# A change to a kernel

A Trainium2 kernel in raw Bass. Each change is traced through the code before it is run; then its result is given, and at the end why.

## The inputs

From the reference program:

~~~python
kernel_name = 'mk_xattn_ffn_d1_seqx_r8_46d9ff'
~~~

The reference program's inputs, by name, type and shape:

~~~text
x: float32 [64, 64, 128]
ctx_2048: float32 [64, 64, 256]
mask_BxS2_fk1: float32 [64, 64]
L0_xattn_W_src: float32 [256, 256]
L0_xattn_b_src: float32 [256]
L0_xattn_W_tgt: float32 [128, 128]
L0_xattn_b_tgt: float32 [128]
L0_xattn_W_out: float32 [128, 256]
L0_xattn_b_out: float32 [128]
L0_ffn_w_gate: float32 [352, 128]
L0_ffn_w_up: float32 [352, 128]
L0_ffn_w_down: float32 [128, 352]
~~~

## The kernel

This version passes the check below. Parts that the changes do not touch are left out, as marked.

~~~python
from contextlib import ExitStack
# ... lines 2 to 8 stand in the diff
AX = mybir.AxisListType
P = 128
B, S, D = 64, 64, 128
C = 256
I = 352
H, HD = 8, 16
BLK = 16
TILES = 4
# ... lines 17 to 23 stand in the diff
WR = I // WP
EPS = 1e-5
U32 = mybir.dt.uint32
NO_SIGN = 0x7FFFFFFF
BIG = 1e30
# ... lines 29 to 31 left out
def past(value):
    return not isinstance(value, int) or value > 0
# ... lines 34 to 37 left out
        for par in range(2):
# ... lines 39 to 41 left out
def on(g):
    return not isinstance(g, int) or 0 <= g < NG
def xattn_ffn(nc, x, ctxT, mask, mask_rows, WsT, bs, WtT, bt, WoT, bo, wg, wu, wd, out):
    with ExitStack() as ctx:
        def sb(name, shape, dt=F32):
            return ctx.enter_context(nc.sbuf_tensor(name, shape, dt))
        def bank(name):
            return ctx.enter_context(nc.psum_tensor(name, [P, 512], F32))
        def sem(name):
# ... lines 51 to 60 stand in the diff
        wtT = sb("wtT", [P, D])
        woT = sb("woT", [P, 2, D])
        b_k, b_v, b_q = sb("b_k", [P, 1]), sb("b_v", [P, 1]), sb("b_q", [P, 1])
        b_out = sb("b_out", [P, 1, D])
        w_rows = sb("w_rows", [WP, 2 * WR, D])
        wd_rows = sb("wd_rows", [P, IP])
        guT = sb("guT", [P, 2, I])
        wdT = sb("wdT", [P, 3, D])
        x_all = sb("x_all", [P, NG * TILES, D])
        xq_all = sb("xq_all", [P, NG * TILES, D])
# ... lines 71 to 91 stand in the diff
        xn2 = sb("xn2", [P, TILES * NB_X, BLK])
        am2, sc2, rc2, iv2 = (sb(n, [P, TILES * NB_X]) for n in ("am2", "sc2", "rc2", "iv2"))
        y2, m2, r2 = (sb(n, [P, TILES * NB_X, BLK]) for n in ("y2", "m2", "r2"))
        xqs = [sb(f"xqs{s}", [P, TILES, D]) for s in range(2)]
        xqT = [sb(f"xqT{s}", [P, GT]) for s in range(2)]
# ... lines 97 to 106 left out
        hT = [sb(f"hT{i}", [P, 3, P]) for i in range(2)]
        y_out = [sb(f"y_out{s}", [P, TILES, D]) for s in range(2)]
# ... lines 109 to 131 stand in the diff
        pe_T, pe_gu, pe_hT, pe_dn = (sem(n) for n in ("pe_T", "pe_gu", "pe_hT", "pe_dn"))
        xqT_sb, sg_ok, h_ok, amh_ok, sch_ok, rch_ok, ivh_ok, yh_ok = (
            sem(n) for n in ("xqT_sb", "sg_ok", "h_ok", "amh_ok", "sch_ok", "rch_ok", "ivh_ok", "yh_ok"))
        a2_ok, ah_ok = sem("a2_ok"), sem("ah_ok")
        mh_ok, uh_ok, rh_ok, hq_ok, hT_sb, yo_ok = (
            sem(n) for n in ("mh_ok", "uh_ok", "rh_ok", "hq_ok", "hT_sb", "yo_ok"))
# ... lines 138 to 145 left out
        def _(sp):
            def load(h, par):
                g, s = h * 2 + par, par
                if past(g - 1):
                    sp.wait_ge(xn_ok, g - 1)
                    sp.sem_inc(held["sp"], 1)
                sp.dma_start(x_all[:, tiles(g), :], x_tiles[:, tiles(g), :]).then_inc(ld_x[s], 16)
                if past(g - 1):
                    sp.wait_ge(pe_v, g - 1)
                    sp.sem_inc(held["sp"], 1)
                if past(g - 1):
                    sp.wait_ge(pe_k, g - 1)
                    sp.sem_inc(held["sp"], 1)
                sp.dma_start(cT[s][:, :, :], cT_halves[:, :, bass.ds(g * GT, GT)]).then_inc(ld_c[s], 16)
                if past(g - 1):
                    sp.wait_ge(qm_ok, g - 1)
                    sp.sem_inc(held["sp"], 1)
                if past(g - 1):
                    sp.wait_ge(nm_ok, g - 1)
                    sp.sem_inc(held["sp"], 1)
# ... lines 166 to 202 stand in the diff
                sp.sem_inc(out_d[s], 16)
            load(0, 0)
            ld(wsT[:, :, :], WsT.rearrange("(c p) o -> p c o", p=P), ld_w)
            ld(wtT[:, :], WtT, ld_w)
            ld(b_k[:, :], bs[0:D, :], ld_w)
            ld(b_v[:, :], bs[D:2 * D, :], ld_w)
# ... lines 209 to 214 left out
            sp.wait_ge(k_zero, 2)
            sp.sem_inc(held["sp"], 1)
            def attn_step(h, par):
                g1 = h * 2 + par
# ... lines 219 to 225 stand in the diff
                attn_step(0, k)
            with sp.Fori(1, NG // 2 - 1) as h:
                for par in range(2):
                    attn_step(h, par)
            for k in range(NG - 2, NG):
                attn_step(k // 2, k % 2)
            def xq_load(h, par):
                g, s = h * 2 + par, par
                sp.wait_ge(xq_ok, g + 2)
                sp.sem_inc(held["sp"], 1)
                if past(g - 1):
                    sp.wait_ge(pe_T, g - 1)
                    sp.sem_inc(held["sp"], 1)
                sp.dma_start(xqs[s][:, :, :], xq_all[:, tiles(g), :]).then_inc(ld_q[s], 16)
            def store(h, par):
                g, s = h * 2 + par, par
                sp.wait_ge(yo_ok, g + 1)
                sp.sem_inc(held["sp"], 1)
                sp.dma_start(out_tiles[:, tiles(g), :], y_out[s][:, :, :]).then_inc(out_d[s], 16)
# ... lines 245 to 250 left out
            for par in range(2):
                store(NG // 2 - 1, par)
            for s in range(2):
                sp.wait_ge(out_d[s], 16 * (NG // 2) + 16)
        @block.gpsimd
        def _(pool):
# ... lines 257 to 281 stand in the diff
                pool.wait_ge(var_sem, g + 1)
                nc.gpsimd.tensor_tensor(res[:, :], var[:, :], minus_half[:, :], ALU.pow).then_inc(ok, 1)
            def s0(h, par):
                g, s = h * 2 + par, par
# ... lines 286 to 296 stand in the diff
                nc.gpsimd.tensor_tensor(xs, xs, b_out[:, :, :].to_broadcast([P, TILES, D]), ALU.add).then_inc(xb_ok, 1)
            def s3(g):
                rstd(var2, ve2, rstd2, rs2, g)
                pool.wait_ge(iv2_ok, g + 1)
                if past(g):
                    pool.wait_ge(r2_ok, g + 1)
                nc.gpsimd.tensor_tensor(y2[:, :, :], xn2[:, :, :],
                                        iv2[:, :].unsqueeze(2).to_broadcast([P, TILES * NB_X, BLK]),
                                        ALU.mult).then_inc(y2_ok, 1)
                pool.wait_ge(r2_ok, g + 2)
                nc.gpsimd.tensor_tensor(xq_all[:, tiles(g), :].rearrange("p t (n k) -> p (t n) k", k=BLK),
# ... lines 308 to 320 stand in the diff
                for par in range(2):
                    attn_step(h, par)
            for k in range(NG - 2, NG + 2):
                attn_step(k // 2, k % 2)
            def y_tile(n, i):
# ... lines 326 to 328 left out
                nc.gpsimd.tensor_tensor(yh[i][:, :].rearrange("p (n k) -> p n k", k=BLK),
                                        hh[i][:, :].rearrange("p (n k) -> p n k", k=BLK),
                                        ivh[i][:, :].unsqueeze(2).to_broadcast([P, NB_H, BLK]),
                                        ALU.mult).then_inc(yh_ok, 1)
            def hq_tile(n, i):
# ... lines 334 to 336 left out
                nc.gpsimd.tensor_tensor(hq[i][:, 0:I].rearrange("p (n k) -> p n k", k=BLK),
                                        rh[i][:, :].rearrange("p (n k) -> p n k", k=BLK),
                                        sch[i][:, :].unsqueeze(2).to_broadcast([P, NB_H, BLK]),
                                        ALU.mult).then_inc(hq_ok, 1)
# ... lines 341 to 350 left out
        def _(act):
            def xnT_evac(g, s):
                act.wait_ge(pe_xnT, g + 1)
# ... lines 354 to 408 stand in the diff
            nc.scalar.copy(guT[:, 1, :], u_bank[0][:, 0:I]).then_inc(w_sb, 1)
            nc.scalar.copy(wdT[:, :, :].rearrange("p c n -> p (c n)"), ht_bank[0][:, 0:IP]).then_inc(w_sb, 1)
            def xqT_evac(g, s):
# ... lines 412 to 414 left out
                nc.scalar.copy(xqT[s][:, :], t_bank[:, :]).then_inc(xqT_sb, 1)
# ... lines 416 to 425 left out
            def hT_evac(n, i):
# ... lines 427 to 429 left out
                nc.scalar.copy(hT[i][:, :, :].rearrange("p c t -> p (c t)"), ht_bank[i][:, 0:IP]).then_inc(hT_sb, 1)
# ... lines 431 to 448 left out
            for k in range(NG - 2, NG + 1):
                ffn_step(k // 2, k % 2)
        @block.vector
        def _(dve):
# ... lines 453 to 459 stand in the diff
                    last = nc.vector.bn_stats(st[:, j, :], x_all[:, tiles(g, 1, j), :].rearrange("p a d -> p (a d)"))
                last.then_inc(ok, 1)
            def aggregate(g, st, mv, ve, st_ok, ag_ok, ok):
                dve.wait_ge(st_ok, g + 1)
                dve.sem_inc(held["dve"], 1)
                for j in range(TILES):
                    last = nc.vector.bn_aggr(mv[:, j, :], st[:, j, :])
                last.then_inc(ag_ok, 1)
                dve.wait_ge(ag_ok, g + 1)
                nc.vector.tensor_scalar(ve[:, :], mv[:, :, 1], EPS, None, ALU.add).then_inc(ok, 1)
            def normalise(g, mv, rs, rs_ok, dst, ok):
                dve.wait_ge(rs_ok, g + 1)
                for j in range(TILES):
                    last = nc.vector.tensor_scalar(dst(j), x_all[:, tiles(g, 1, j), :].rearrange("p a d -> p (a d)"),
                                                   mv[:, j, 0:1], rs[:, j:j + 1], ALU.subtract, ALU.mult)
                last.then_inc(ok, 1)
            def s0_stats(h, par):
                g = h * 2 + par
                dve.wait_ge(ld_x[par], (h + 1) * 16)
                stats(g, st1, stat1)
                aggregate(g, st1, mv1, ve1, stat1, aggr1, var1)
            def s0_apply(g):
# ... lines 482 to 504 stand in the diff
                xs = x_all[:, tiles(g), :]
                nc.vector.tensor_tensor(xs, w0[:, :].rearrange("p (t d) -> p t d", t=TILES), xs, ALU.add).then_inc(x1_ok, 1)
            def x2_add(g):
                dve.wait_ge(pe_ou, g + 2)
                dve.wait_ge(x1_ok, g + 1)
                xs = x_all[:, tiles(g), :]
# ... lines 511 to 532 stand in the diff
                normalise(g, mv2, rs2, rstd2,
                          lambda j: xn2[:, j * NB_X:(j + 1) * NB_X, :].rearrange("p n k -> p (n k)"), xn2_ok)
                dve.wait_ge(xn2_ok, g + 1)
                nc.vector.tensor_reduce(am2[:, :], xn2[:, :, :], AX.X, ALU.max,
                                        apply_absolute_value=True).then_inc(am2_ok, 1)
                dve.wait_ge(am2_ok, g + 1)
                if past(g):
                    dve.wait_ge(xq_ok, g + 1)
                nc.vector.tensor_scalar(sc2[:, :], am2[:, :], 1.0 / 6.0, 1e-12, ALU.mult, ALU.max).then_inc(sc2_ok, 1)
                dve.wait_ge(sc2_ok, g + 1)
                nc.vector.reciprocal(rc2[:, :], sc2[:, :]).then_inc(rc2_ok, 1)
                dve.wait_ge(rc2_ok, g + 1)
                nc.vector.tensor_scalar(iv2[:, :], rc2[:, :], DOWN, None, ALU.mult).then_inc(iv2_ok, 1)
            def s3_round(g):
                dve.wait_ge(y2_ok, g + 2)
                nc.vector.tensor_scalar(m2[:, :, :].bitcast(U32), y2[:, :, :].bitcast(U32), NO_SIGN, None,
                                        ALU.bitwise_and).then_inc(a2_ok, 1)
                dve.wait_ge(a2_ok, g + 1)
                nc.vector.tensor_scalar(m2[:, :, :], m2[:, :, :], FLOOR, MAGIC, ALU.max, ALU.mult).then_inc(m2_ok, 1)
                dve.wait_ge(m2_ok, g + 1)
                if past(g):
                    dve.wait_ge(xq_ok, g + 1)
                nc.vector.tensor_tensor(r2[:, :, :], y2[:, :, :], m2[:, :, :], ALU.add).then_inc(u2_ok, 1)
                dve.wait_ge(u2_ok, g + 1)
                nc.vector.tensor_tensor(r2[:, :, :], r2[:, :, :], m2[:, :, :], ALU.subtract).then_inc(r2_ok, 1)
# ... lines 558 to 562 left out
            def quantise(w, rows, nb):
# ... lines 564 to 573 left out
                link(nc.vector.tensor_tensor(a, y, m, ALU.add))
                link(nc.vector.tensor_tensor(a, a, m, ALU.subtract))
                link(nc.vector.tensor_tensor(w, a, per_block(sc), ALU.mult))
            s0_stats(0, 0)
            s0_apply(0)
            def attn_step(h, par):
# ... lines 580 to 611 stand in the diff
                aggregate(g, st2, mv2, ve2, stat2, aggr2, var2)
            for k in range(2):
# ... lines 614 to 624 left out
            def h_scale(n, i):
# ... lines 626 to 628 left out
                nc.vector.tensor_tensor(hh[i][:, :], u_bank[i][:, 0:I], sg[i][:, :], ALU.mult).then_inc(h_ok, 1)
# ... lines 630 to 635 left out
                nc.vector.tensor_scalar(sch[i][:, :], amh[:, :], 1.0 / 6.0, 1e-12,
                                        ALU.mult, ALU.max).then_inc(sch_ok, 1)
# ... lines 638 to 671 left out
        def _(pe):
            def xn_transpose(g):
                pe.wait_ge(xn_ok, g + 1)
                if past(g):
                    pe.wait_ge(x1_ok, g)
                for j in range(TILES):
                    last = nc.tensor.transpose(w0[:, j * P:(j + 1) * P], xn[:, j, :], ident[:, :])
                last.then_inc(pe_xnT, 1)
            def k_project(g, h, s):
                pe.wait_ge(ld_c[s], (h + 1) * 16)
                if past(g - 2):
                    pe.wait_ge(x2_ok, g - 2 + 1)
                for c in range(2):
                    last = nc.tensor.matmul(w1[:, :], wsT[:, c, 0:D], cT[s][:, c, :], start=(c == 0), stop=(c == 1))
                last.then_inc(pe_k, 1)
            def q_project(g, s):
                pe.wait_ge(xnT_sb, g + 1)
                nc.tensor.matmul(w0[:, :], wtT[:, :], xnT[s][:, :], start=True, stop=True).then_inc(pe_q, 1)
            def v_project(g, s):
                pe.wait_ge(qm_ok, g + 1)
                for j in range(TILES):
                    for c in range(2):
                        last = nc.tensor.matmul(w0[:, j * P:(j + 1) * P], cT[s][:, c, j * P:(j + 1) * P],
                                                wsT[:, c, D:2 * D], start=(c == 0), stop=(c == 1))
                last.then_inc(pe_v, 1)
            def out_x(g, s):
                pe.wait_ge(v_sb, g + 1)
                for j in range(TILES):
# ... lines 700 to 784 stand in the diff
                            k_project(g1, h, par)
                        if j == 1:
                            q_project(g1, par)
                        if j == 2:
# ... lines 789 to 811 stand in the diff
                last.then_inc(w_t, 1)
            for c in range(3):
                last = nc.tensor.transpose(ht_bank[0][:, c * P:(c + 1) * P], wd_rows[:, c * P:(c + 1) * P], ident[:, :])
            last.then_inc(w_t, 1)
            def xq_transpose(g, h, s):
                pe.wait_ge(ld_q[s], (h + 1) * 16)
                if past(g):
                    pe.wait_ge(xqT_sb, g)
                for j in range(TILES):
                    last = nc.tensor.transpose(t_bank[:, j * P:(j + 1) * P], xqs[s][:, j, :], ident[:, :])
                last.then_inc(pe_T, 1)
            def gate_up(g, j, s):
# ... lines 824 to 828 left out
                for c, b in enumerate((g_bank[i], u_bank[i])):
                    last = nc.tensor.matmul(b[:, 0:I], xqT[s][:, j * P:(j + 1) * P], guT[:, c, :],
                                            start=True, stop=True)
                last.then_inc(pe_gu, 1)
            def h_transpose(n, i):
# ... lines 834 to 836 left out
                for c in range(3):
                    last = nc.tensor.transpose(ht_bank[i][:, c * P:(c + 1) * P], hq[i][:, c * P:(c + 1) * P], ident[:, :])
                last.then_inc(pe_hT, 1)
            def down(n, g, j):
# ... lines 841 to 844 left out
                for c in range(3):
                    last = nc.tensor.matmul(d_bank[:, j * P:(j + 1) * P], hT[j % 2][:, c, :], wdT[:, c, :],
# ... lines 847 to 869 left out
def lagged(g, n):
    return not isinstance(g, int) or 0 <= n < NG * TILES
def kernel(x, ctx_2048, mask_BxS2_fk1, L0_xattn_W_src, L0_xattn_b_src, L0_xattn_W_tgt, L0_xattn_b_tgt,
           L0_xattn_W_out, L0_xattn_b_out, L0_ffn_w_gate, L0_ffn_w_up, L0_ffn_w_down):
    import numpy as np
# ... lines 875 to 882 stand in the diff
        "x": lay(np.asarray(x).reshape(B * S, D)),
# ... lines 884 to 893 stand in the diff
        "wu": lay(np.asarray(L0_ffn_w_up)),
        "wd": lay(np.asarray(L0_ffn_w_down)),
    }
    nc = bacc.Bacc("TRN2", target_bir_lowering=False, num_devices=1)
    args = [nc.dram_tensor(f"in_{n}", a.shape, mybir.dt.from_np(a.dtype), kind="ExternalInput").ap()
# ... lines 899 to 903 left out
~~~

## The check

Each version is built for the chip and then run in the instruction-level simulator with its race detector on. The run must end, and the outputs must be finite and agree with the reference within bounds. A version can fail by a data race, a semaphore race, a deadlock, NaN or inf, wrong values, a read of memory that it has not written, or a refusal by the build. The simulator fills memory that was never written with NaN and refuses most reads of bytes that still belong to an earlier tile.

## Change 1, to the kernel above

~~~diff
--- before.py
+++ after.py
@@ -2,7 +2,6 @@
 import concourse.bass as bass
 from concourse import mybir
 F32 = mybir.dt.float32
-F16 = mybir.dt.float16
 BF16 = mybir.dt.bfloat16
 ALU = mybir.AluOpType
 ACT = mybir.ActivationFunctionType
@@ -17,7 +16,6 @@
 GT = TILES * P
 NG = B * S // GT
 PAIRS = H // 2
-VW = HD + 1
 IP = 384
 NB_X, NB_H = D // BLK, I // BLK
 WP = 88
@@ -51,10 +49,7 @@
             return ctx.enter_context(nc.semaphore(name))
         def sems(name, n=2):
             return [sem(f"{name}{i}") for i in range(n)]
-        k_dram = [nc.dram_tensor(f"k_dram{s}", (2, 4, HD, PAIRS, GT), F16, kind="Internal").ap() for s in range(2)]
-        q_dram = [nc.dram_tensor(f"q_dram{s}", (2, 4, HD, PAIRS, GT), F16, kind="Internal").ap() for s in range(2)]
         ident = sb("ident", [P, P])
-        neg_ident = sb("neg_ident", [P, P], BF16)
         sel = sb("sel", [2, 2, S], BF16)
         minus_half = sb("minus_half", [P, TILES])
         wsT = sb("wsT", [P, 2, 2 * D])
@@ -71,21 +66,21 @@
         cT = [sb(f"cT{s}", [P, 2, GT]) for s in range(2)]
         mask_bc = [sb(f"mask_bc{s}", [P, GT]) for s in range(2)]
         mask_b = [sb(f"mask_b{s}", [2, TILES, S]) for s in range(2)]
-        neg_mask = [sb(f"neg_mask{s}", [2, TILES, 2, S], BF16) for s in range(2)]
+        neg_mask = [sb(f"neg_mask{s}", [2, TILES, S], BF16) for s in range(2)]
         st1, mv1 = sb("st1", [P, TILES, 6]), sb("mv1", [P, TILES, 2])
         ve1, rs1 = sb("ve1", [P, TILES]), sb("rs1", [P, TILES])
         xn = sb("xn", [P, TILES, D])
         xnT = [sb(f"xnT{s}", [P, GT]) for s in range(2)]
-        q_m = sb("q_m", [P, GT])
-        q_half = [sb(f"q_half{i}", [P, GT], F16) for i in range(2)]
-        k_half = [sb(f"k_half{i}", [P, GT], F16) for i in range(2)]
-        q_st = [sb(f"q_st{s}", [P, PAIRS, GT], F16) for s in range(2)]
-        k_st = [sb(f"k_st{s}", [P, PAIRS, 2, GT], F16) for s in range(2)]
-        val = [sb(f"val{s}", [P, TILES, 2, PAIRS, 2 * VW]) for s in range(2)]
-        mx = [sb(f"mx{i}", [P, H], BF16) for i in range(2)]
-        prob = [sb(f"prob{i}", [P, PAIRS, 2, S]) for i in range(2)]
+        q_m = [sb(f"q_m{s}", [P, GT]) for s in range(2)]
+        kf = [sb(f"kf{s}", [P, GT]) for s in range(2)]
+        k_bd = [sb(f"k_bd{s}", [P, H, GT]) for s in range(2)]
+        val = [sb(f"val{s}", [P, TILES, 2, PAIRS, 2 * HD]) for s in range(2)]
+        mx = [sb(f"mx{i}", [P, H]) for i in range(2)]
+        neg_mx = [sb(f"neg_mx{i}", [P, H]) for i in range(2)]
+        prob = [sb(f"prob{j}", [P, H * S]) for j in range(TILES)]
+        den = [sb(f"den{i}", [P, H]) for i in range(2)]
         rden = [sb(f"rden{i}", [P, H]) for i in range(2)]
-        upd = [sb(f"upd{s}", [P, TILES, D]) for s in range(2)]
+        probT = [sb(f"probT{i}", [P, PAIRS, P]) for i in range(2)]
         updT = sb("updT", [P, GT])
         st2, mv2 = sb("st2", [P, TILES, 6]), sb("mv2", [P, TILES, 2])
         ve2, rs2 = sb("ve2", [P, TILES]), sb("rs2", [P, TILES])
@@ -109,23 +104,21 @@
         wq_a, wq_y, wq_m = (sb(n, [P, 2 * WR * D]) for n in ("wq_a", "wq_y", "wq_m"))
         wq_sc, wq_rc = sb("wq_sc", [P, 2 * WR * NB_X]), sb("wq_rc", [P, 2 * WR * NB_X])
         banks = [bank(f"bank{i}") for i in range(8)]
-        sb_bank, st_bank, av_bank = banks[0:2], banks[2:4], banks[4:6]
+        sb_bank, pt_bank, av_bank = banks[0:2], banks[2:4], banks[4:6]
         w0, w1 = banks[6], banks[7]
         g_bank, u_bank, ht_bank, t_bank, d_bank = banks[0:2], banks[2:4], banks[4:6], banks[6], banks[7]
         held = {n: sem(f"held_{n}") for n in ("sp", "pool", "dve")}
         ld_w, ld_fw, ld_x, ld_c, ld_m = sem("ld_w"), sem("ld_fw"), sems("ld_x"), sems("ld_c"), sems("ld_m")
-        wr_q, wr_k = sems("wr_q"), sems("wr_k")
-        stk_q, stk_k, ld_q, out_d = sems("stk_q"), sems("stk_k"), sems("ld_q"), sems("out_d")
-        c_zero, c_id, k_zero, v_zero, v_one = (sem(n) for n in ("c_zero", "c_id", "k_zero", "v_zero", "v_one"))
+        mv_k, ld_q, out_d = sems("mv_k"), sems("ld_q"), sems("out_d")
+        c_zero, c_id, k_zero, v_zero = (sem(n) for n in ("c_zero", "c_id", "k_zero", "v_zero"))
         fw_zero, w_step, w_t, w_sb = (sem(n) for n in ("fw_zero", "w_step", "w_t", "w_sb"))
         pe_xnT, pe_k, pe_q, pe_v, pe_ox = (sem(n) for n in ("pe_xnT", "pe_k", "pe_q", "pe_v", "pe_ox"))
-        pe_sb, pe_st, pe_av, pe_updT, pe_ou = (sem(n) for n in ("pe_sb", "pe_st", "pe_av", "pe_updT", "pe_ou"))
+        pe_sb, pe_pt, pe_av, pe_ou = (sem(n) for n in ("pe_sb", "pe_pt", "pe_av", "pe_ou"))
         stat1, aggr1, var1, rstd1, xn_ok, xb_ok, nm_ok = (
             sem(n) for n in ("stat1", "aggr1", "var1", "rstd1", "xn_ok", "xb_ok", "nm_ok"))
-        xnT_sb, kh_ok, kl_ok, qm_ok, qh_ok, ql_ok, v_sb, x1_ok = (
-            sem(n) for n in ("xnT_sb", "kh_ok", "kl_ok", "qm_ok", "qh_ok", "ql_ok", "v_sb", "x1_ok"))
-        mx_ok, p_ok, rd_ok, upd_ok, updT_sb, x2_ok = (
-            sem(n) for n in ("mx_ok", "p_ok", "rd_ok", "upd_ok", "updT_sb", "x2_ok"))
+        xnT_sb, kf_ok, qm_ok, v_sb, x1_ok = (sem(n) for n in ("xnT_sb", "kf_ok", "qm_ok", "v_sb", "x1_ok"))
+        mx_ok, nmx_ok, p_ok, rd_ok, pn_ok, pT_sb, updT_sb, x2_ok = (
+            sem(n) for n in ("mx_ok", "nmx_ok", "p_ok", "rd_ok", "pn_ok", "pT_sb", "updT_sb", "x2_ok"))
         stat2, aggr2, var2, rstd2, xn2_ok, am2_ok, sc2_ok, rc2_ok, iv2_ok, y2_ok, m2_ok, u2_ok, r2_ok, xq_ok = (
             sem(n) for n in ("stat2", "aggr2", "var2", "rstd2", "xn2_ok", "am2_ok", "sc2_ok", "rc2_ok",
                              "iv2_ok", "y2_ok", "m2_ok", "u2_ok", "r2_ok", "xq_ok"))
@@ -166,37 +159,15 @@
                 sp.dma_start(mask_bc[s][:, :],
                              mask_rows[:, bass.ds(g * GT, GT)].to_broadcast([P, GT])).then_inc(ld_m[s], 16)
                 sp.dma_start(mask_b[s][:, :, :], mask_tiles[:, tiles(g), :]).then_inc(ld_m[s], 16)
-            def stack(h, par):
+            def spread_k(h, par):
                 g, s = h * 2 + par, par
-                k_view = k_dram[s].rearrange("e (a b) d p t -> e (d p) b a t", a=2)
-                q_view = q_dram[s].rearrange("e (a b) d p t -> e (d p) a b t", a=2)
-                sp.wait_ge(kh_ok, g + 1)
-                sp.sem_inc(held["sp"], 1)
-                sp.wait_ge(kl_ok, g + 1)
-                sp.sem_inc(held["sp"], 1)
-                for e in range(2):
-                    for i in range(2):
-                        sp.dma_start(k_view[e, :, i], k_half[i][64 * e:64 * e + 64, :].unsqueeze(1).to_broadcast(
-                            [64, 2, GT])).then_inc(wr_k[s], 16)
-                sp.wait_ge(wr_k[s], 16 * 4 * (h + 1))
+                sp.wait_ge(kf_ok, g + 1)
                 sp.sem_inc(held["sp"], 1)
                 if past((g - 1) * TILES):
-                    sp.wait_ge(pe_st, (g - 1) * TILES)
+                    sp.wait_ge(pe_sb, (g - 1) * TILES)
                     sp.sem_inc(held["sp"], 1)
-                for e in range(2):
-                    sp.dma_start(k_st[s][64 * e:64 * e + 64, :, e, :],
-                                 k_dram[s][e].rearrange("i d p t -> (i d) p t")).then_inc(stk_k[s], 16)
-                sp.wait_ge(qh_ok, g + 1)
-                sp.sem_inc(held["sp"], 1)
-                sp.wait_ge(ql_ok, g + 1)
-                sp.sem_inc(held["sp"], 1)
-                for e in range(2):
-                    for i in range(2):
-                        sp.dma_start(q_view[e, :, i], q_half[i][64 * e:64 * e + 64, :].unsqueeze(1).to_broadcast(
-                            [64, 2, GT])).then_inc(wr_q[s], 16)
-                sp.wait_ge(wr_q[s], 16 * 4 * (h + 1))
-                sp.sem_inc(held["sp"], 1)
-                sp.dma_start(q_st[s][:, :, :], q_dram[s].rearrange("e i d p t -> (e i d) p t")).then_inc(stk_q[s], 16)
+                for i in range(H):
+                    sp.dma_start(k_bd[s][HD * i:HD * (i + 1), i, :], kf[s][HD * i:HD * (i + 1), :]).then_inc(mv_k[s], 16)
             def ld(dst, src, s):
                 sp.dma_start(dst, src).then_inc(s, 16)
             for s in range(2):
@@ -219,7 +190,7 @@
                 if on(g1):
                     if not isinstance(g1, int) or g1 + 1 < NG:
                         load_next(h, par)
-                    stack(h, par)
+                    spread_k(h, par)
             def load_next(h, par):
                 load(h + par, 1 - par)
             for k in range(2):
@@ -257,25 +228,15 @@
             pool.sem_inc(y2_ok, 1)
             pool.sem_inc(xq_ok, 1)
             nc.gpsimd.memset(ident[:, :], 0.0).then_inc(c_zero, 1)
-            nc.gpsimd.memset(neg_ident[:, :], 0.0).then_inc(c_zero, 1)
             nc.gpsimd.memset(sel[:, :, :], 0.0).then_inc(c_zero, 1)
             nc.gpsimd.memset(minus_half[:, :], -0.5).then_inc(c_zero, 1)
-            pool.wait_ge(c_zero, 4)
+            pool.wait_ge(c_zero, 3)
             nc.gpsimd.affine_select(out=ident[:, :], in_=ident[:, :], compare_op=ALU.not_equal, fill=1.0,
-                                    base=0, pattern=[[-1, P]], channel_multiplier=1).then_inc(c_id, 1)
-            nc.gpsimd.affine_select(out=neg_ident[:, :], in_=neg_ident[:, :], compare_op=ALU.not_equal, fill=-1.0,
                                     base=0, pattern=[[-1, P]], channel_multiplier=1).then_inc(c_id, 1)
             nc.gpsimd.affine_select(out=sel[:, :, :], in_=sel[:, :, :], compare_op=ALU.not_equal, fill=1.0,
                                     base=0, pattern=[[-1, 2], [0, S]], channel_multiplier=1).then_inc(c_id, 1)
             for s in range(2):
                 nc.gpsimd.memset(val[s][:, :, :, :, :], 0.0).then_inc(v_zero, 1)
-            pool.wait_ge(v_zero, 2)
-            for s in range(2):
-                for e in range(2):
-                    c = e * VW + HD
-                    nc.gpsimd.memset(val[s][64 * e:64 * e + 64, :, :, :, c:c + 1].rearrange(
-                        "r t b p c -> r (t b) (p c)"), 1.0).then_inc(v_one, 1)
-                    pool.wait_ge(v_one, 2 * s + e + 1)
             for i in range(2):
                 nc.gpsimd.memset(hq[i][:, I:IP], 0.0).then_inc(fw_zero, 1)
             def rstd(var_sem, var, ok, res, g):
@@ -286,11 +247,10 @@
                 rstd(var1, ve1, rstd1, rs1, g)
                 pool.wait_ge(ld_m[s], (h + 1) * 32)
                 if past((g - 1) * TILES):
-                    pool.wait_ge(pe_st, (g - 1) * TILES)
+                    pool.wait_ge(pe_sb, (g - 1) * TILES)
                 pool.sem_inc(held["pool"], 1)
-                nc.gpsimd.tensor_scalar(neg_mask[s][:, :, :, :],
-                                        mask_b[s][:, :, :].unsqueeze(2).to_broadcast([2, TILES, 2, S]),
-                                        BIG, -BIG, ALU.mult, ALU.add).then_inc(nm_ok, 1)
+                nc.gpsimd.tensor_scalar(neg_mask[s][:, :, :], mask_b[s][:, :, :], BIG, -BIG,
+                                        ALU.mult, ALU.add).then_inc(nm_ok, 1)
                 pool.wait_ge(ld_w, 16 * 7)
                 pool.wait_ge(xn_ok, g + 1)
                 xs = x_all[:, tiles(g), :]
@@ -308,13 +268,22 @@
                                         r2[:, :, :],
                                         sc2[:, :].unsqueeze(2).to_broadcast([P, TILES * NB_X, BLK]),
                                         ALU.mult).then_inc(xq_ok, 1)
+            def normalise_probs(n, j):
+                pool.wait_ge(rd_ok, n + 1)
+                p3 = prob[j][:, :].rearrange("p (h s) -> p h s", h=H)
+                nc.gpsimd.tensor_tensor(p3, p3, rden[j % 2][:, :].unsqueeze(2).to_broadcast([P, H, S]),
+                                        ALU.mult).then_inc(pn_ok, 1)
             s0(0, 0)
             def attn_step(h, par):
                 g1 = h * 2 + par
-                if on(g1 + 1):
-                    s0(h + par, 1 - par)
-                if on(g1 - 2):
-                    s3(g1 - 2)
+                g2, g3 = g1 - 1, g1 - 2
+                for j in range(TILES):
+                    if lagged(g2, g2 * TILES + j - 1):
+                        normalise_probs(g2 * TILES + j - 1, (j - 1) % TILES)
+                    if j == 0 and on(g1 + 1):
+                        s0(h + par, 1 - par)
+                    if j == 3 and on(g3):
+                        s3(g3)
             for k in range(2):
                 attn_step(0, k)
             with pool.Fori(1, NG // 2 - 1) as h:
@@ -354,55 +323,54 @@
                 if past(g - 1):
                     act.wait_ge(pe_ox, g - 1)
                 nc.scalar.copy(xnT[s][:, :], w0[:, :]).then_inc(xnT_sb, 1)
-            def k_high(g, h, s):
+            def k_evac(g, h, s):
                 act.wait_ge(pe_k, g + 1)
-                if past(g):
-                    act.wait_ge(wr_k[1 - s], 16 * 4 * (h + s))
-                nc.scalar.activation(k_half[0][:, :], w1[:, :], ACT.Identity, bias=b_k[:, 0:1]).then_inc(kh_ok, 1)
-            def q_high(g, h, s):
-                act.wait_ge(qm_ok, g + 1)
-                if past(g):
-                    act.wait_ge(wr_q[1 - s], 16 * 4 * (h + s))
-                nc.scalar.copy(q_half[0][:, :], q_m[:, :]).then_inc(qh_ok, 1)
+                if past(h):
+                    act.wait_ge(mv_k[s], 16 * H * h)
+                nc.scalar.activation(kf[s][:, :], w1[:, :], ACT.Identity, bias=b_k[:, 0:1]).then_inc(kf_ok, 1)
             def v_evac(g, s):
                 act.wait_ge(pe_v, g + 1)
                 if past((g - 1) * TILES):
                     act.wait_ge(pe_av, (g - 1) * TILES)
-                act.wait_ge(v_one, 4)
+                act.wait_ge(v_zero, 2)
                 vp = w0[:, :].rearrange("r (t p e d) -> r t p e d", t=TILES, p=PAIRS, e=2)
                 for b in range(2):
                     for e in range(2):
-                        last = nc.scalar.copy(val[s][64 * e:64 * e + 64, :, b, :, VW * e:VW * e + HD],
+                        last = nc.scalar.copy(val[s][64 * e:64 * e + 64, :, b, :, HD * e:HD * (e + 1)],
                                               vp[64 * b:64 * b + 64, :, :, e, :])
                 last.then_inc(v_sb, 1)
-            def exp(n, i):
-                act.wait_ge(pe_st, n + 1)
-                if past(n - 1):
-                    act.wait_ge(pe_av, n - 1)
-                nc.scalar.activation(prob[i][:, :, :, :].rearrange("r p b t -> r (p b t)"), st_bank[i][:, :],
-                                     ACT.Exp, scale=float(HD) ** -0.5).then_inc(p_ok, 1)
-            def updT_evac(g):
-                act.wait_ge(pe_updT, g + 2)
+            def exp(n, j):
+                i = j % 2
+                act.wait_ge(nmx_ok, n + 1)
+                if past(n - 3):
+                    act.wait_ge(pe_pt, n - 3)
+                if past(n - 1):
+                    act.wait_ge(rd_ok, n - 1)
+                for hd in range(H):
+                    last = nc.scalar.activation(prob[j][:, hd * S:(hd + 1) * S], sb_bank[i][:, hd * S:(hd + 1) * S],
+                                                ACT.Exp, bias=neg_mx[i][:, hd:hd + 1], scale=float(HD) ** -0.5,
+                                                accum_out=den[i][:, hd:hd + 1])
+                last.then_inc(p_ok, 1)
+            def updT_evac(g, s):
+                act.wait_ge(pe_av, (g + 1) * TILES)
                 if past(g):
                     act.wait_ge(pe_ou, g + 1)
-                nc.scalar.activation(updT[:, :], w1[:, :], ACT.Identity, bias=b_v[:, 0:1]).then_inc(updT_sb, 1)
+                nc.scalar.activation(updT[:, :], av_bank[s][:, :], ACT.Identity, bias=b_v[:, 0:1]).then_inc(updT_sb, 1)
             act.wait_ge(ld_w, 16 * 7)
             def attn_step(h, par):
                 g1 = h * 2 + par
                 g2, g3 = g1 - 1, g1 - 2
                 for j in range(TILES):
-                    if on(g1):
-                        if j == 0:
-                            xnT_evac(g1, par)
-                            k_high(g1, h, par)
-                        if j == 1:
-                            q_high(g1, h, par)
-                    if on(g3) and j == 1:
-                        updT_evac(g3)
+                    if on(g1) and j == 0:
+                        xnT_evac(g1, par)
+                    if on(g3) and j == 2:
+                        updT_evac(g3, par)
+                    if on(g2):
+                        exp(g2 * TILES + j, j)
+                    if on(g1) and j == 0:
+                        k_evac(g1, h, par)
                     if on(g1) and j == 2:
                         v_evac(g1, par)
-                    if on(g2):
-                        exp(g2 * TILES + j, j % 2)
             run_steps(act, attn_step)
             act.wait_ge(w_t, 3)
             nc.scalar.copy(guT[:, 0, :], g_bank[0][:, 0:I]).then_inc(w_sb, 1)
@@ -453,7 +421,7 @@
             dve.sem_inc(x2_ok, 1)
             dve.sem_inc(r2_ok, 1)
             for s in range(2):
-                nc.vector.memset(k_st[s][:, :, :, :], 0.0).then_inc(k_zero, 1)
+                nc.vector.memset(k_bd[s][:, :, :], 0.0).then_inc(k_zero, 1)
             def stats(g, st, ok):
                 dve.sem_inc(held["dve"], 1)
                 for j in range(TILES):
@@ -482,23 +450,13 @@
                 if past(g):
                     dve.wait_ge(pe_xnT, g)
                 normalise(g, mv1, rs1, rstd1, lambda j: xn[:, j, :], xn_ok)
-            def k_low(g, h, s):
-                dve.wait_ge(pe_k, g + 1)
-                dve.wait_ge(kh_ok, g + 1)
-                nc.vector.scalar_tensor_tensor(out=k_half[1][:, :], in0=w1[:, :], scalar=b_k[:, 0:1],
-                                               in1=k_half[0][:, :], op0=ALU.add, op1=ALU.subtract).then_inc(kl_ok, 1)
             def q_masked(g, h, s):
                 dve.wait_ge(pe_q, g + 1)
                 dve.wait_ge(ld_m[s], (h + 1) * 32)
-                if past(g):
-                    dve.wait_ge(qh_ok, g)
-                if past(g):
-                    dve.wait_ge(ql_ok, g)
-                nc.vector.scalar_tensor_tensor(out=q_m[:, :], in0=w0[:, :], scalar=b_q[:, 0:1],
+                if past((g - 1) * TILES):
+                    dve.wait_ge(pe_sb, (g - 1) * TILES)
+                nc.vector.scalar_tensor_tensor(out=q_m[s][:, :], in0=w0[:, :], scalar=b_q[:, 0:1],
                                                in1=mask_bc[s][:, :], op0=ALU.add, op1=ALU.mult).then_inc(qm_ok, 1)
-            def q_low(g):
-                dve.wait_ge(qh_ok, g + 1)
-                nc.vector.tensor_tensor(q_half[1][:, :], q_m[:, :], q_half[0][:, :], ALU.subtract).then_inc(ql_ok, 1)
             def x1_add(g):
                 dve.wait_ge(pe_ox, g + 1)
                 dve.wait_ge(xb_ok, g + 1)
@@ -511,22 +469,22 @@
                 nc.vector.tensor_tensor(xs, w1[:, :].rearrange("p (t d) -> p t d", t=TILES), xs, ALU.add).then_inc(x2_ok, 1)
             def row_max(n, i):
                 dve.wait_ge(pe_sb, n + 1)
-                if past(n - 1):
-                    dve.wait_ge(pe_st, n - 1)
                 nc.vector.tensor_reduce(mx[i][:, :], sb_bank[i][:, :].rearrange("p (h s) -> p h s", h=H),
                                         AX.X, ALU.max).then_inc(mx_ok, 1)
-            def attend_norm(g, j, s):
-                n, i = g * TILES + j, j % 2
-                dve.wait_ge(pe_av, n + 1)
-                o = av_bank[i][:, 0:H * VW].rearrange("p (h d) -> p h d", h=H)
-                nc.vector.reciprocal(rden[i][:, :], o[:, :, HD]).then_inc(rd_ok, 1)
-                dve.wait_ge(rd_ok, n + 1)
-                if j == 0:
-                    if past(g - 1):
-                        dve.wait_ge(pe_updT, g)
-                nc.vector.tensor_tensor(upd[s][:, j, :].rearrange("p (h d) -> p h d", h=H), o[:, :, 0:HD],
-                                        rden[i][:, :].unsqueeze(2).to_broadcast([P, H, HD]),
-                                        ALU.mult).then_inc(upd_ok, 1)
+                dve.wait_ge(mx_ok, n + 1)
+                if past(n - 1):
+                    dve.wait_ge(p_ok, n - 1)
+                nc.vector.tensor_scalar(neg_mx[i][:, :], mx[i][:, :], -float(HD) ** -0.5, None, ALU.mult).then_inc(nmx_ok, 1)
+            def row_sum(n, i):
+                dve.wait_ge(p_ok, n + 1)
+                if past(n - 1):
+                    dve.wait_ge(pn_ok, n - 1)
+                nc.vector.reciprocal(rden[i][:, :], den[i][:, :]).then_inc(rd_ok, 1)
+            def probT_evac(n, i):
+                dve.wait_ge(pe_pt, n + 1)
+                if past(n - 1):
+                    dve.wait_ge(pe_av, n - 1)
+                nc.vector.tensor_copy(probT[i][:, :, :].rearrange("p a t -> p (a t)"), pt_bank[i][:, :]).then_inc(pT_sb, 1)
             def s3_scale(g):
                 if past(g):
                     dve.wait_ge(y2_ok, g + 1)
@@ -580,32 +538,27 @@
                 g1 = h * 2 + par
                 g2, g3 = g1 - 1, g1 - 2
                 for j in range(TILES):
-                    if j == 0 and on(g3):
-                        attend_norm(g3, TILES - 1, par)
+                    n = g2 * TILES + j
+                    if lagged(g2, n - 2):
+                        probT_evac(n - 2, j % 2)
                     if on(g2):
-                        row_max(g2 * TILES + j, j % 2)
-                    if j >= 1 and on(g2):
-                        attend_norm(g2, j - 1, 1 - par)
-                    if on(g1):
-                        if j == 0:
-                            k_low(g1, h, par)
-                        if j == 1:
-                            q_masked(g1, h, par)
-                            q_low(g1)
-                    if j == 2:
-                        if on(g3):
-                            x2_add(g3)
-                            stat_wait(g3)
-                        if on(g1 + 1):
-                            s0_stats(h + par, 1 - par)
-                    if j == 3:
-                        if on(g1):
-                            x1_add(g1)
-                        if on(g1 + 1):
-                            s0_apply(g1 + 1)
-                        if on(g3):
-                            s3_scale(g3)
-                            s3_round(g3)
+                        row_max(n, j % 2)
+                    if lagged(g2, n - 1):
+                        row_sum(n - 1, (j - 1) % 2)
+                    if j == 0 and on(g1 + 1):
+                        s0_stats(h + par, 1 - par)
+                    if j == 1 and on(g1):
+                        q_masked(g1, h, par)
+                    if j == 1 and on(g1 + 1):
+                        s0_apply(g1 + 1)
+                    if j == 2 and on(g3):
+                        x2_add(g3)
+                        stat_wait(g3)
+                    if j == 3 and on(g1):
+                        x1_add(g1)
+                    if j == 3 and on(g3):
+                        s3_scale(g3)
+                        s3_round(g3)
             def stat_wait(g):
                 dve.wait_ge(x2_ok, g + 2)
                 stats(g, st2, stat2)
@@ -700,85 +653,65 @@
                     last = nc.tensor.matmul(w0[:, j * P:(j + 1) * P], xnT[s][:, j * P:(j + 1) * P], woT[:, 0, :],
                                             start=True, stop=True)
                 last.then_inc(pe_ox, 1)
-            def score_rows(g, h, j, s):
+            def scores(g, h, j, s):
                 n, i = g * TILES + j, j % 2
                 if j == 0:
-                    if past(16 * h):
-                        pe.wait_ge(stk_q[s], 16 * h)
-                    if past(16 * 2 * h):
-                        pe.wait_ge(stk_k[s], 16 * 2 * h)
+                    pe.wait_ge(qm_ok, g + 1)
+                    pe.wait_ge(mv_k[s], 16 * H * h)
                     pe.wait_ge(nm_ok, g + 1)
                 if past(n - 1):
-                    pe.wait_ge(mx_ok, n - 1)
+                    pe.wait_ge(p_ok, n - 1)
                 nc.tensor.matmul(sb_bank[i][:, :], sel[:, :, :].rearrange("r b s -> r (b s)"),
-                                 neg_mask[s][:, j, 0:1, :].to_broadcast([2, H, S]), start=True, stop=False,
+                                 neg_mask[s][:, j:j + 1, :].to_broadcast([2, H, S]), start=True, stop=False,
                                  skip_group_check=True)
+                for b in range(2):
+                    t = slice(j * P + b * S, j * P + (b + 1) * S)
+                    last = nc.tensor.matmul(sb_bank[i][64 * b:64 * b + 64, :], q_m[s][:, t], k_bd[s][:, :, t],
+                                            start=False, stop=True, skip_group_check=True)
+                last.then_inc(pe_sb, 1)
+            def prob_transpose(n, j):
+                i = j % 2
+                pe.wait_ge(pn_ok, n + 1)
+                if past(n - 1):
+                    pe.wait_ge(pT_sb, n - 1)
                 for p in range(PAIRS):
-                    for b in range(2):
-                        t = slice(j * P + b * S, j * P + (b + 1) * S)
-                        last = nc.tensor.matmul(sb_bank[i][64 * b:64 * b + 64, p * 2 * S:(p + 1) * 2 * S],
-                                                q_st[s][:, p, t], k_st[s][:, p, :, t], start=False, stop=True,
-                                                skip_group_check=True)
-                last.then_inc(pe_sb, 1)
-            def score_columns(g, j, s):
-                n, i = g * TILES + j, j % 2
-                pe.wait_ge(mx_ok, n + 1)
-                if past(n - 1):
-                    pe.wait_ge(p_ok, n - 1)
-                nc.tensor.matmul(st_bank[i][:, :], neg_mask[s][:, j, :, :].rearrange("r e s -> r (e s)"),
-                                 sel[:, :, :].rearrange("r b s -> r (b s)").unsqueeze(1).to_broadcast([2, PAIRS, P]),
-                                 start=True, stop=False, skip_group_check=True)
-                for p in range(PAIRS):
-                    for e in range(2):
-                        nc.tensor.matmul(st_bank[i][64 * e:64 * e + 64, p * P:(p + 1) * P],
-                                         mx[i][:, 2 * p + e:2 * p + e + 1].to_broadcast([P, S]), neg_ident[:, :],
-                                         start=False, stop=False, skip_group_check=True)
-                for p in range(PAIRS):
-                    for b in range(2):
-                        t = slice(j * P + b * S, j * P + (b + 1) * S)
-                        for e in range(2):
-                            last = nc.tensor.matmul(st_bank[i][64 * e:64 * e + 64, p * P + b * S:p * P + (b + 1) * S],
-                                                    k_st[s][:, p, e, t], q_st[s][:, p, t], start=False, stop=True,
-                                                    skip_group_check=True)
-                last.then_inc(pe_st, 1)
-            def attend(g, j, s):
-                n, i = g * TILES + j, j % 2
-                pe.wait_ge(p_ok, n + 1)
+                    last = nc.tensor.transpose(pt_bank[i][:, p * P:(p + 1) * P], prob[j][:, p * P:(p + 1) * P], ident[:, :])
+                last.then_inc(pe_pt, 1)
+            def attend(n, g, j, s):
+                pe.wait_ge(pT_sb, n + 1)
                 pe.wait_ge(v_sb, g + 1)
-                if past(n - 1):
-                    pe.wait_ge(upd_ok, n - 1)
-                for p in range(PAIRS):
-                    for b in range(2):
-                        last = nc.tensor.matmul(av_bank[i][64 * b:64 * b + 64, p * 2 * VW:(p + 1) * 2 * VW],
-                                                prob[i][:, p, b, :], val[s][:, j, b, p, :], start=True, stop=True)
+                if j == 0 and past(g - 1):
+                    pe.wait_ge(updT_sb, g - 1)
+                for b in range(2):
+                    for p in range(PAIRS):
+                        last = nc.tensor.matmul(av_bank[s][32 * p:32 * p + 32, j * P + b * S:j * P + (b + 1) * S],
+                                                val[s][:, j, b, p, :], probT[j % 2][:, p, b * S:(b + 1) * S],
+                                                start=True, stop=True)
                 last.then_inc(pe_av, 1)
-            def upd_transpose(g, s):
-                pe.wait_ge(upd_ok, (g + 1) * TILES)
+            def out_upd(g):
+                pe.wait_ge(updT_sb, g + 1)
                 if on(g + 2):
-                    pe.wait_ge(kl_ok, g + 3)
-                    pe.wait_ge(kh_ok, g + 3)
+                    pe.wait_ge(kf_ok, g + 3)
                 if past(g):
                     pe.wait_ge(x2_ok, g + 1)
-                for j in range(TILES):
-                    last = nc.tensor.transpose(w1[:, j * P:(j + 1) * P], upd[s][:, j, :], ident[:, :])
-                last.then_inc(pe_updT, 1)
-            def out_upd(g):
-                pe.wait_ge(updT_sb, g + 1)
                 for j in range(TILES):
                     last = nc.tensor.matmul(w1[:, j * P:(j + 1) * P], updT[:, j * P:(j + 1) * P], woT[:, 1, :],
                                             start=True, stop=True)
                 last.then_inc(pe_ou, 1)
             pe.sem_inc(pe_ou, 1)
-            pe.sem_inc(pe_updT, 1)
-            pe.wait_ge(c_id, 3)
+            pe.wait_ge(c_id, 2)
             pe.wait_ge(ld_w, 16 * 7)
             def attn_step(h, par):
                 g1 = h * 2 + par
                 g2, g3 = g1 - 1, g1 - 2
                 h2 = h + par
                 for j in range(TILES):
+                    n = g2 * TILES + j
+                    gl, jl, sl = (g2, j - 2, 1 - par) if j >= 2 else (g3, j + 2, par)
+                    if lagged(g2, n - 2):
+                        prob_transpose(n - 2, jl)
                     if on(g2):
-                        score_rows(g2, h2, j, 1 - par)
+                        scores(g2, h2, j, 1 - par)
                     if on(g1):
                         if j == 0:
                             xn_transpose(g1)
@@ -789,23 +722,17 @@
                             v_project(g1, par)
                         if j == 3:
                             out_x(g1, par)
-                    if j == 0 and on(g3):
-                        attend(g3, TILES - 1, par)
-                    if j >= 1 and on(g2):
-                        attend(g2, j - 1, 1 - par)
-                    if on(g3):
-                        if j == 1:
-                            upd_transpose(g3, par)
-                        if j == 2:
-                            out_upd(g3)
-                    if on(g2):
-                        score_columns(g2, j, 1 - par)
+                    if on(g3) and j == 2:
+                        out_upd(g3)
+                    if lagged(g2, n - 2):
+                        attend(n - 2, gl, jl, sl)
             run_steps(pe, attn_step)
             pe.wait_ge(w_step, 20)
             pe.wait_ge(fw_zero, 3)
-            pe.wait_ge(mx_ok, NG * TILES)
             pe.wait_ge(p_ok, NG * TILES)
-            pe.wait_ge(upd_ok, NG * TILES)
+            pe.wait_ge(pT_sb, NG * TILES)
+            pe.wait_ge(updT_sb, NG)
+            pe.wait_ge(x2_ok, NG + 1)
             for gate, b in ((0, g_bank[0]), (1, u_bank[0])):
                 for r in range(WR):
                     last = nc.tensor.transpose(b[:, r * WP:(r + 1) * WP], w_rows[:, gate * WR + r, :], ident[0:WP, 0:WP])
@@ -875,8 +802,6 @@
     import concourse.bacc as bacc
     from concourse.bass_utils import run_bass_kernel_spmd
     lay = np.ascontiguousarray
-    def by_element(a):
-        return a.reshape(*a.shape[:-1], PAIRS, 2, HD).transpose(*range(a.ndim - 1), a.ndim, a.ndim + 1, a.ndim - 1).reshape(a.shape)
     ws, b_src = np.asarray(L0_xattn_W_src).T, np.asarray(L0_xattn_b_src)
     mask = np.asarray(mask_BxS2_fk1)
     arrays = {
@@ -884,10 +809,10 @@
         "ctxT": lay(np.asarray(ctx_2048).reshape(B * S, C).T),
         "mask": lay(mask),
         "mask_rows": lay(mask.reshape(1, B * S)),
-        "WsT": lay(np.concatenate([by_element(ws[:, :D]), ws[:, D:]], axis=1)),
-        "bs": lay(np.concatenate([by_element(b_src[:D]), b_src[D:]]).reshape(2 * D, 1)),
-        "WtT": lay(by_element(np.asarray(L0_xattn_W_tgt).T)),
-        "bt": lay(by_element(np.asarray(L0_xattn_b_tgt)).reshape(D, 1)),
+        "WsT": lay(ws),
+        "bs": lay(b_src.reshape(2 * D, 1)),
+        "WtT": lay(np.asarray(L0_xattn_W_tgt).T),
+        "bt": lay(np.asarray(L0_xattn_b_tgt).reshape(D, 1)),
         "WoT": lay(np.asarray(L0_xattn_W_out).T),
         "bo": lay(np.asarray(L0_xattn_b_out).reshape(1, D)),
         "wg": lay(np.asarray(L0_ffn_w_gate)),
~~~

### Trace

1. Hunks in order.
   - Setup: F16, VW, the DRAM scratch and `neg_ident` go.
   - Buffers: `neg_mask` loses a dimension; `q_m`, `kf` and `k_bd` have two slots; `prob` has four; `neg_mx`, `den` and `probT` are new; `upd` goes.
   - Banks and semaphores: `st_bank` becomes `pt_bank`; new semaphores are `mv_k`, `kf_ok`, `nmx_ok`, `pn_ok`, `pe_pt` and `pT_sb`.
   - SP: `spread_k` sends eight DMAs per group.
   - Pool: fewer constants, the `s0` wait moves to `pe_sb`, and `normalise_probs` is added to the step.
   - ACT: `k_evac`, a per-head `exp`, and `updT_evac` from `av_bank[s]`.
   - DVE: `row_max` with `neg_mx`, `row_sum`, `probT_evac`, and a new step order.
   - PE: `scores`, `prob_transpose`, `attend`, `out_upd`, and new end waits.
   - Host: `by_element` goes.

2. Space. The old attention buffers hold about 46.5 KiB: q_m 2, halves 4, q_st 8, k_st 16, val 8.5, prob 4, upd 4. The new ones hold about 60 KiB: q_m 4, kf 4, k_bd 32, val 8, prob 8, probT 4. Growth is about 13.5 KiB. The total cannot be formed exactly because some allocations are left out. The printed ones leave ample room below the roughly 208 KiB that the Trainium skill's SBUF page gives as usable.

3. Shapes. `q_m[s][:, t]` is [128, 64] and `k_bd[s][:, :, t]` is [128, 8, 64], so the output is [64, 512], one full bank. `attend` uses `val[s][:, j, b, p, :]` [128, 32] and `probT` [128, 64], and writes [32, 64] at partitions 0, 32, 64 and 96. Rows 32p + 16e + d are the natural head order. The layout closes.

4. Do the zeros of `k_bd` precede its diagonal blocks? SP runs `sp.wait_ge(k_zero, 2)` before any `attn_step`, and DVE increments `k_zero` on both memsets. For the counts, each group adds 8*16 = 128 to `mv_k[s]`. In step g1=1, g2=0 and h2=1, so the wait is 128. In step 2, g2=1 in slot 1 and h2=1, so it is 128 again. In step 3, g2=2 and h2=2, so it is 256. Each is the full completion count.

5. Could `k_project(1)` overwrite w1 while `k_evac(0)` reads it? PE issues `scores(0)` first. It waits for `mv_k[0]` at 128, which follows SP's `kf_ok` wait. At step 3, `x2_ok` ≥ 2 covers the add of group 0. `out_upd(g)` waits `kf_ok, g + 3`, covering the evacuation in the same step. w1 is ordered.

6. Pool and PE now depend on each other in both directions. PE executes `pe.wait_ge(pn_ok, n + 1)` in `prob_transpose`, and only `normalise_probs` on Pool increments `pn_ok`. Pool executes `pool.wait_ge(pe_sb, (g - 1) * TILES)` in `s0`, and only `scores` on PE increments `pe_sb`. Question: can the two queues cross?

7. Step g1=0. Pool at j=0 has g2=-1, so `lagged(-1, -5)` is false, then `s0(0, 1)` runs for g=1. `past(0)` is false, so no `pe_sb` wait is emitted. For j=1..3, n-1 is -4..-2 and all are skipped. PE runs only the projections. Nothing blocks here through this pair.

8. Step g1=1, Pool side. g2=0. At j=0 `lagged(0, -1)` is false, so there is no `normalise_probs`. `on(2)` holds, so `s0(1, 0)` is called with g=2. There `past((2 - 1) * 4)` is `past(4)`, true, and Pool waits for `pe_sb` ≥ 4. `normalise_probs(0, 0)` comes only at j=1 of this step, behind that wait.

9. Step g1=1, PE side.
   - j=0: `lagged(0, -2)` is false, then `scores(0)` makes `pe_sb` 1.
   - j=1: `lagged(0, -1)` is false, then `scores(1)` makes `pe_sb` 2.
   - j=2: n=2 and `lagged(0, 0)` is true, so `prob_transpose(0, 0)` is issued before `scores(2)`. It waits for `pn_ok` ≥ 1.

   `scores(2)` and `scores(3)` stand behind that wait.

10. Could an initial increment open it? The new Pool constant section has none for `pn_ok`, and PE increments only `pe_ou` at its start. No changed hunk adds another producer of `pn_ok` or `pe_sb`. Could another engine release it? DVE `row_sum(0)` can make `rd_ok` 1 after `exp(0)`, but Pool has not reached the wait for it inside `normalise_probs`, and the one in `exp(2)` stands behind `nmx_ok` ≥ 3, which needs `scores(2)`. The count on `pe_sb` stays at 2 and the count on `pn_ok` at 0.

11. Does the wait really have to be 4? `s0` for g=2 rewrites `neg_mask[0]`, which `scores(0..3)` read at j=0..3, so all four must finish. The cycle is `s0(2)` → `scores(3)` → `prob_transpose(0)` → `normalise_probs(0)` → `s0(2)`. Each engine's own stream is followed in program order, and a blocked wait holds what follows it on Pool and PE alike. Timing cannot avoid it.

12. Remaining places. The `prob[j]` reuse is covered by `pe_pt` ≥ n-3, because tile n-4 is the earlier holder. `den[i]` is covered by `rd_ok` ≥ n-1, `neg_mx[i]` by `p_ok` ≥ n-1, and `rden[i]` by `pn_ok` ≥ n-1. `pt_bank[i]` is covered by `pT_sb` ≥ n-1. `av_bank[s]` is covered by `updT_sb` ≥ g-1, the evacuation of group g-2. `sb_bank[i]` is covered by `p_ok` ≥ n-1, which follows `row_max` through `nmx_ok`. No race appears among them.

13. Weighing. No build refusal, race or bad value was found before the cycle. The stop comes in the second attention step on every schedule, with Pool waiting for `pe_sb` 4 at value 2 and PE waiting for `pn_ok` 1 at value 0. The forecast is a deadlock.

Verdict before the run: it deadlocks (chance of passing: 3 in 100).

### Result

The version deadlocked.

~~~text
DeadlockException: Deadlock detected!
simulate(): machine quiescent with 44 timeline(s) still parked — deadlock:
  core 0 I-133: parked on SemWait { wait: SyncWait { sync_type: semaphore, id: 128, ant_name: Some("pe_v"), wait_mode: sem_ge_reg, wait_value: None, wait_reg: Some("SP_tmp_113") }, receive_overhead_ns: 0 }
  core 0 I-1392: parked on SemWait { wait: SyncWait { sync_type: semaphore, id: 131, ant_name: Some("pe_pt"), wait_mode: sem_ge_imm, wait_value: Some(1), wait_reg: None }, receive_overhead_ns: 7 }
  core 0 I-2644: parked on SemWait { wait: SyncWait { sync_type: semaphore, id: 150, ant_name: Some("pn_ok"), wait_mode: sem_ge_imm, wait_value: Some(1), wait_reg: None }, receive_overhead_ns: 29 }
[cut]
~~~

## Trying a fix

Steps 8 to 11 found this fault. The message shows PE parked on `pn_ok` at 1, and `pe_pt` at 1 is what `probT_evac` awaits behind it. The repair tried here lets Pool reach its normalisations before the `pe_sb` wait, while `rstd` stays early because `s0_apply` needs it.

~~~diff
--- before.py
+++ after.py
@@ -246,4 +246,6 @@
                 g, s = h * 2 + par, par
                 rstd(var1, ve1, rstd1, rs1, g)
+            def s0_mask(h, par):
+                g, s = h * 2 + par, par
                 pool.wait_ge(ld_m[s], (h + 1) * 32)
                 if past((g - 1) * TILES):
@@ -275,4 +277,5 @@
                                         ALU.mult).then_inc(pn_ok, 1)
             s0(0, 0)
+            s0_mask(0, 0)
             def attn_step(h, par):
                 g1 = h * 2 + par
@@ -283,4 +286,6 @@
                     if j == 0 and on(g1 + 1):
                         s0(h + par, 1 - par)
+                    if j == 3 and on(g1 + 1):
+                        s0_mask(h + par, 1 - par)
                     if j == 3 and on(g3):
                         s3(g3)
~~~

At `j == 3` Pool has issued the normalisation of tile 4*g2+2, whose `rd_ok` follows `row_max` of tile 4*g2+3, so `pe_sb` already stands at 4*g1. `nm_ok` and `xb_ok` arrive later, but their first users on PE, SP and DVE stand in later steps. No count or buffer changes. The remaining risk is a race or wrong value in the rewritten attention that the early stop hid; none was found on a walk through one full step. Chance of passing: 82 in 100.

The patched version passed the check.

The run confirms that the mask write, moved behind `normalise_probs` at `j == 3`, breaks the cycle, and it shows no second fault; the patched version was not run on a chip. It cures the fault and keeps the whole change. It gives up the early place of the mask write and of the bias add with `xb_ok`. No other printed place needs mending.

## Why change 1 failed

A blocked wait holds everything behind it in its queue, so a wait must not stand ahead of work that its own fulfilment needs. The rule comes from each engine's program order. Before the change Pool had the same early wait, on `pe_st`, but in the attention steps PE waited for Pool's `nm_ok` once per group and for no per-tile Pool result. A chip would hang too, since these waits can never be met (not run).

The trace in hindsight. Steps 8 and 9 decided it, and they hold: Pool needs `pe_sb` 4 before `normalise_probs(0, 0)`, while PE stops at 2 before `prob_transpose(0, 0)`. Step 10 finds no other producer of `pn_ok` in the printed lines, and the message agrees. Pool's value of 4 in step 13 is derived from the code. Step 2 could not form the space total because some allocations are left out; the build reached simulation, so no refusal came first. The reuse waits of step 12 recount correctly, and the patched version keeps those lines and passes.

To carry over. When a change adds a per-tile stage on an engine that another engine waits for, walk both queues through the first overlapping steps. Check that no wait placed ahead of that stage asks for a count that the other engine reaches only after it has the stage's result. A wait for results that do not need the stage may stay ahead of it.
